# A change to a kernel

A Trainium2 kernel in raw Bass. Each change is traced through the code before it is run; then its result is given, and at the end why.

## The inputs

The reference program's inputs, by name, type and shape:

~~~text
x: float32 [64, 32, 512]
ctx_1024: float32 [64, 257, 512]
mask_Bx1x1xS2_fk0: float32 [64, 1, 1, 257]
L0_xattn_Wq: float32 [512, 512]
L0_xattn_bq: float32 [512]
L0_xattn_Wk: float32 [512, 512]
L0_xattn_bk: float32 [512]
L0_xattn_Wv: float32 [512, 512]
L0_xattn_bv: float32 [512]
L0_xattn_Wo: float32 [512, 512]
L0_xattn_bo: float32 [512]
L0_attn_in_proj_w: float32 [512, 2048]
L0_attn_conv_w: float32 [1024, 1, 4]
L0_attn_conv_b: float32 [1024]
L0_attn_x_proj_w: float32 [1024, 33]
L0_attn_dt_w: float32 [1024]
L0_attn_dt_b: float32 [1024]
L0_attn_A_log: float32 [1024, 16]
L0_attn_D: float32 [1024]
L0_attn_out_proj_w: float32 [1024, 512]
L0_ffn_w1: float32 [2048, 512]
L0_ffn_b1: float32 [2048]
L0_ffn_w2: float32 [512, 2048]
L0_ffn_b2: float32 [512]
~~~

## The kernel

This version passes the check below. Parts that the changes do not touch are left out, as marked.

~~~python
from contextlib import ExitStack
import concourse.bass as bass
from concourse import mybir
P = 128
ALU = mybir.AluOpType
ACT = mybir.ActivationFunctionType
AX = mybir.AxisListType
F32 = mybir.dt.float32
BF16 = mybir.dt.bfloat16
RMAX = bass.bass_isa.ReduceOp.max
B, S, D = 64, 32, 512
KEYS = 257
H, DEPTH = 16, 32
DI, NS, TAPS = 1024, 16, 4
FF = 2048
DC, IC, FC = D // P, DI // P, FF // P
BT = P // S
NT = B // BT
HC = P // DEPTH
KF = 2 * P
TB = 512
QSCALE = float(DEPTH) ** -0.5
NEG = -1.0e9
LN_EPS, Q_EPS = 1e-5, 1e-8
ROUND = 1.5 * 2.0 ** 23
LOWEST = -3.0e38
def wait(engine, semaphore, value):
    if isinstance(value, int) and value <= 0:
        return
    engine.wait_ge(semaphore, value)
def perceiver_kernel(nc, x, ctx_kv, mask, Wq, bq, Wk, bk, Wv, bv, Wo, bo, Win, conv_w, conv_b, Wx,
# ... lines 32 to 35 left out
    vlast_dram = nc.dram_tensor("vlast_dram", [B, D], F32, kind="Internal").ap()
    bcd_dram = nc.dram_tensor("bcd_dram", [2 * NS + 1, P], F32, kind="Internal").ap()
    x2_dram = nc.dram_tensor("x2_dram", [NT * P, D], F32, kind="Internal").ap()
    xn3_dram = nc.dram_tensor("xn3_dram", [P, DC, NT * P], F32, kind="Internal").ap()
    sw2_dram = nc.dram_tensor("sw2_dram", [1, D], F32, kind="Internal").ap()
    with ExitStack() as ctx:
        def sem(name):
            return ctx.enter_context(nc.semaphore(name))
        bank = [ctx.enter_context(nc.psum_tensor(f"bank{i}", [P, 512], F32)) for i in range(8)]
        def keep(name, shape, dt=F32):
            return ctx.enter_context(nc.sbuf_tensor(name, shape, dt))
# ... lines 47 to 50 left out
        def sb(name, shape, dt=F32):
            return first.enter_context(nc.sbuf_tensor(name, shape, dt))
        wq_sb = sb("wq_sb", [P, DC, D])
        wk_sb = sb("wk_sb", [P, DC, D])
        wv_sb = sb("wv_sb", [P, DC, D])
        wo_sb = sb("wo_sb", [P, DC, D])
        win_sb = sb("win_sb", [P, DC, 2 * DI])
# ... lines 58 to 65 left out
        ctx_sb = sb("ctx_sb", [P, 2, D])
        ctxT = sb("ctxT", [P, DC, KF])
        klastT = sb("klastT", [P, DC, B])
        KT = sb("KT", [P, DC, KEYS + 1])
        V = sb("V", [P, 2, 2, D])
# ... lines 71 to 74 left out
        PT = sb("PT", [P, 2, DC, P])
        PTl = sb("PTl", [1, DC, P])
        Qd = sb("Qd", [P, DC, BT, P])
        oT = sb("oT", [P, DC, P])
        soft = sb("soft", [P, 4, DC])
# ... lines 80 to 90 left out
        BC = sb("BC", [P, 2 * NS + 1, P])
        dA = sb("dA", [P, 2, NS * BT, S])
        hb = sb("hb", [P, NS, P])
        xpad = hb[:].rearrange("p n q -> p (n q)")[:, 0:IC * BT * (S + TAPS - 1)].rearrange(
            "p (e s) -> p e s", s=S + TAPS - 1)
        x2 = sb("x2", [P, D])
# ... lines 97 to 100 left out
        def sc(name, shape, dt=F32):
            return second.enter_context(nc.sbuf_tensor(name, shape, dt))
# ... lines 103 to 138 left out
        ctxT_psum = sem("ctxT_psum")
        ctxT_copied = sem("ctxT_copied")
        k_psum = sem("k_psum")
        k_copied = sem("k_copied")
        kcol_copied = sem("kcol_copied")
        v_psum = sem("v_psum")
        v_copied = sem("v_copied")
        qk_psum = sem("qk_psum")
        scored = sem("scored")
# ... lines 148 to 207 left out
        h_maxed = sem("h_maxed")
        hr_step = sem("hr_step")
        hq_ready = sem("hq_ready")
        y_psum = sem("y_psum")
        row_step = sem("row_step")
        row_prep = sem("row_prep")
        xb_ready = sem("xb_ready")
        f_scaled = sem("f_scaled")
        wT_copied_v = sem("wT_copied_v")
        fmax_step = sem("fmax_step")
        o_ready = sem("o_ready")
        x2_loaded = [sem("x2_loaded0"), sem("x2_loaded1")]
        out_stored = [sem("out_stored0"), sem("out_stored1")]
        block = ctx.enter_context(nc.Block())
        SCANS = [{"c": range(0, 4), "d": range(4, 7)},
                 {"a": range(7, 9), "b": range(9, 10), "c": range(10, 13), "d": range(13, 15)},
                 {"a": range(15, 17), "b": range(17, 18), "c": range(18, 21), "d": range(21, 23)},
                 {"a": range(23, 24), "b": range(24, 25), "c": range(25, 27), "d": range(27, 29),
                  "e": range(29, 30), "f": range(30, 32)}]
        DECAYS = {(0, "p"): (0,), (0, "q"): (1,), (0, "d"): (2,), (1, "b"): (3,), (1, "d"): (4,),
                  (2, "b"): (5,), (2, "d"): (6,), (3, "c"): (7,)}
        def schedule(part, engine):
            part.load_context(0)
            part.kv_transpose(0, 0)
            part.load_context(1)
            part.kv_keys(0, 0)
            part.kv_values(0, 0)
            part.ln_q(0)
            part.q_product(0)
            part.q_spread(0)
            def interval(ta, tm, tail, more):
                for b in range(BT):
                    following = ta is not None and (b < BT - 1 or more)
                    g = ta * BT + b if ta is not None else None
                    start = b == 0 and tm is not None
                    def place(name):
                        if tm is not None:
                            part.decays(tm, DECAYS.get((b, name), ()))
                            part.scans(tm, SCANS[b].get(name, ()))
                    if start:
                        part.mamba_pad(tm)
                        if tail:
                            part.mamba_gated(tm - 1)
                    if b == 0 and ta is not None:
                        part.residual(ta)
                    if ta is not None:
                        part.scores(g, ta, b)
                    if start:
                        if tail:
                            part.mamba_out(tm - 1, ta)
                        part.mamba_conv(tm)
                    elif following:
                        part.kv_transpose(g + 1, 0)
                        if not isinstance(g, int) or g + 2 < B:
                            part.load_context(g + 2)
                    place("a")
                    if ta is not None:
                        part.softmax(g)
                    if start:
                        part.mamba_gates(tm)
                        if tail:
                            part.out_sum(tm - 1)
                        part.mamba_bcd(tm, ta)
                        if following:
                            part.kv_transpose(g + 1, ta - 1)
                            if not isinstance(g, int) or g + 2 < B:
                                part.load_context(g + 2)
                        if tail:
                            part.out_norm(tm - 1)
                        part.mamba_keep(tm)
                        part.mamba_dt(tm)
                    place("b")
                    place("p")
                    if following:
                        part.kv_keys(g + 1, ta if b == 0 else 0)
                    place("q")
                    if ta is not None:
                        part.transpose_p(g, following, ta if b == 0 else 0)
                        if following:
                            part.kv_values(g + 1, (b + 1) % 2)
                    if start and tail:
                        part.out_transpose(tm - 1, tm)
                    place("c")
                    if ta is not None:
                        part.weigh_values(g, ta, b)
                        if b == 0 and more:
                            part.ln_q(ta + 1)
                        if b == BT - 1:
                            part.wo_product(ta)
                            if more:
                                part.q_product(ta + 1)
                    place("d")
                    if ta is not None and b == BT - 1:
                        part.x1_write(ta)
                        if more:
                            part.q_spread(ta + 1)
                        place("e")
                        part.mamba_norm(ta)
                        part.mamba_transpose(ta)
                        part.mamba_in(ta)
                    elif b == BT - 1:
                        place("e")
                    place("f")
            interval(0, None, False, True)
            interval(1, 0, False, True)
            with engine.Fori(2, NT - 1) as t:
                interval(t, t - 1, True, True)
            interval(NT - 1, NT - 2, True, False)
            interval(None, NT - 1, True, False)
            part.mamba_gated(NT - 1)
            part.mamba_out(NT - 1, None)
            part.out_sum(NT - 1)
            part.out_norm(NT - 1)
            part.out_transpose(NT - 1, NT - 1)
        class Part:
            def load_context(self, g): pass
            def kv_transpose(self, g, summed): pass
            def kv_keys(self, g, t): pass
            def kv_values(self, g, r): pass
            def ln_q(self, t): pass
            def q_product(self, t): pass
            def q_spread(self, t): pass
            def residual(self, t): pass
            def scores(self, g, t, b): pass
            def softmax(self, g): pass
            def transpose_p(self, g, following, t): pass
            def weigh_values(self, g, t, b): pass
            def wo_product(self, t): pass
            def x1_write(self, t): pass
            def mamba_norm(self, t): pass
            def mamba_transpose(self, t): pass
            def mamba_in(self, t): pass
            def mamba_pad(self, t): pass
            def mamba_conv(self, t): pass
            def mamba_gates(self, t): pass
            def mamba_bcd(self, t, ta): pass
            def mamba_keep(self, t): pass
            def mamba_dt(self, t): pass
            def decays(self, t, chunks): pass
            def scans(self, t, steps): pass
            def mamba_gated(self, t): pass
            def mamba_out(self, t, ta): pass
            def out_sum(self, t): pass
            def out_norm(self, t): pass
            def out_transpose(self, t, now): pass
        def tile_rows(t):
            return bass.ds(t * P, P)
        def wT_in(n):
            return bank[n % 4][:, 0:256].bitcast(BF16).rearrange("p (k q) -> p k q", k=4)
        def wT_out(n):
            if n < FC:
                return w1qT[:, :, n * P:(n + 1) * P]
            j, q = (n - FC) // 4, (n - FC) % 4
            return w2qT[:, 4 * q:4 * (q + 1), j * P:(j + 1) * P]
        def apart(engine):
            engine.sem_inc(passed, 1)
        KV_DMAS, OTHER_DMAS = 7, 12
        @block.sync
        def _(sp):
            with nc.allow_non_contiguous_dma(reason="small vectors, once"):
                sp.dma_start(idf[:], ident_f).then_inc(kv_loaded, 16)
                sp.dma_start(idb[:], ident_b).then_inc(kv_loaded, 16)
                sp.dma_start(ln_out[0:B, 0, :], ctx_kv[:, KEYS - 1, :]).then_inc(last_rows, 16)
                sp.dma_start(wv_sb[:], Wv.rearrange("(c p) n -> p c n", p=P)).then_inc(kv_loaded, 16)
                sp.dma_start(wk_sb[:], Wk.rearrange("(c p) n -> p c n", p=P)).then_inc(kv_loaded, 16)
                for i, v in enumerate((bq, bk, bv)):
                    sp.dma_start(bqkv[:, i, :], v.rearrange("(c p) -> p c", p=P)).then_inc(kv_loaded, 16)
            class Loads(Part):
                def load_context(self, g):
                    wait(sp, ctxT_psum, 2 * g)
                    sp.dma_start(ctx_sb[:], ctx_kv[g, 0:KF, :].rearrange("(h p) d -> p h d", p=P)
                                 ).then_inc(ctx_loaded, 16)
                    wait(sp, mask_scaled, g)
                    sp.dma_start(maskb[:], mask_rows[g].partition_broadcast(P)).then_inc(mask_loaded, 16)
                def transpose_p(self, g, following, t):
                    wait(sp, o_psum, g)
                    sp.dma_start(vlast[:], vlast_dram[bass.ds(g, 1), :]).then_inc(vlast_loaded, 16)
                def ln_q(self, t):
                    wait(sp, xbo_ready, t)
                    wait(sp, ln_done[0], t)
                    sp.dma_start(x_sb[:], x_rows[tile_rows(t), :]).then_inc(x_loaded, 16)
                    if isinstance(t, int) and t == 0:
                        rest_of_setup()
                def mamba_bcd(self, t, ta):
                    wait(sp, bc_loaded, 16 * t)
                    sp.wait_ge(bcd_copied, t + 1)
                    sp.dma_start(bcd_dram, bcd[:]).then_inc(bcd_stored, 16)
                    sp.wait_ge(bcd_stored, 16 * (t + 1))
                    apart(sp)
                    wait(sp, scan_step, 4 * IC * t)
                    sp.dma_start(BC[:], bcd_dram.partition_broadcast(P)).then_inc(bc_loaded, 16)
                def out_sum(self, t):
                    sp.wait_ge(x2_ready, t + 1)
                    apart(sp)
                    sp.dma_start(x2_dram[tile_rows(t), :], x2[:]).then_inc(x2_stored, 16)
                def out_transpose(self, t, now):
                    sp.wait_ge(xn3T_copied, t + 1)
                    apart(sp)
                    sp.dma_start(xn3_dram[:, :, tile_rows(t)], xn3T[:]).then_inc(xn3_stored, 16)
# ... lines 407 to 448 left out
        def _(pe):
# ... lines 450 to 455 left out
            for c in range(DC):
                pe.matmul(bank[1][0:B, :], hb[:, c, 0:B], wv_sb[:, c, :], start=(c == 0), stop=(c == DC - 1))
            for m in range(DC):
                for c in range(DC):
                    last = pe.matmul(bank[2][:, m * B:(m + 1) * B], wk_sb[:, c, m * P:(m + 1) * P], hb[:, c, 0:B],
                                     start=(c == 0), stop=(c == DC - 1))
            last.then_inc(last_psum, 1)
            pe.wait_ge(setup, 2)
            class Products(Part):
                def kv_transpose(self, g, summed):
                    wait(pe, v_copied, 2 * g)
                    pe.wait_ge(ctx_loaded, 16 * (g + 1))
                    for h in range(2):
                        if h == 1:
                            wait(pe, x2_ready, summed)
                        for c in range(DC):
                            last = pe.transpose(bank[h][:, c * P:(c + 1) * P], ctx_sb[:, h, c * P:(c + 1) * P], idf[:])
                        last.then_inc(ctxT_psum, 1)
                def kv_keys(self, g, t):
                    pe.wait_ge(ctxT_copied, 2 * (g + 1))
                    wait(pe, x1_ready, t)
                    for j in range(2):
                        for m in (2 * j, 2 * j + 1):
                            for c in range(DC):
                                last = pe.matmul(bank[2 + j][:, (m % 2) * KF:(m % 2 + 1) * KF],
                                                 wk_sb[:, c, m * P:(m + 1) * P], ctxT[:, c, :],
                                                 start=(c == 0), stop=(c == DC - 1))
                        last.then_inc(k_psum, 1)
                def kv_values(self, g, r):
                    for h in range(2):
                        for c in range(DC):
                            last = pe.matmul(bank[h][:], ctxT[:, c, h * P:(h + 1) * P], wv_sb[:, c, :],
                                             start=(c == 0), stop=(c == DC - 1))
                        last.then_inc(v_psum, 1)
                def scores(self, g, t, b):
                    if b == 0:
                        pe.wait_ge(qd_ready, HC * (t + 1))
                    pe.wait_ge(k_copied, DC * (g + 1))
                    pe.wait_ge(kcol_copied, g + 1)
                    for m in range(DC):
                        if m == 1:
                            wait(pe, o_copied, HC * g)
                        if m >= 2:
                            pe.wait_ge(scored, DC * g + m - 1)
                        pe.matmul(bank[4 + m % 2][:, 0:KEYS], Qd[:, m, b, :], KT[:, m, 0:KEYS],
                                  start=True, stop=True).then_inc(qk_psum, 1)
                def transpose_p(self, g, following, t):
                    pe.wait_ge(p_ready, DC * (g + 1))
                    if following:
                        pe.wait_ge(k_copied, DC * (g + 2))
                    wait(pe, bcd_copied, t)
                    for h in range(2):
                        for m in range(DC):
                            last = pe.transpose(bank[2 + h][:, m * P:(m + 1) * P], Pr[:, m, h * P:(h + 1) * P], idf[:])
                        last.then_inc(pt_psum, 1)
                    for m in range(DC):
                        last = pe.transpose(bank[4][0:1, m * P:(m + 1) * P], Pr[:, m, KF:KEYS], idf[:])
                    last.then_inc(pt_psum, 1)
                def weigh_values(self, g, t, b):
                    r = b % 2
                    pe.wait_ge(v_copied, 2 * (g + 1))
                    pe.wait_ge(pt_copied, 2 * (g + 1))
                    pe.wait_ge(pt1_copied, g + 1)
                    pe.wait_ge(vlast_loaded, 16 * (g + 1))
                    for m in range(DC):
                        o = bank[5][:, m * P:(m + 1) * P]
                        for h in range(2):
                            pe.matmul(o, V[:, r, h, m * P:(m + 1) * P], PT[:, h, m, :], start=(h == 0), stop=False)
                        last = pe.matmul(o, vlast[0:1, m * P:(m + 1) * P], PTl[0:1, m, :], start=False, stop=True)
                    last.then_inc(o_psum, 1)
                def wo_product(self, t):
                    pe.wait_ge(o_copied, HC * BT * (t + 1))
                    for m in range(DC):
                        last = pe.matmul(bank[2][:], oT[:, m, :], wo_sb[:, m, :], start=(m == 0), stop=(m == DC - 1))
                    last.then_inc(wo_psum, 1)
                def q_product(self, t):
                    pe.wait_ge(ln_done[0], t + 1)
                    if isinstance(t, int) and t == 0:
                        pe.wait_ge(k_copied, DC)
                        pe.wait_ge(wq_scaled, 2)
                    for c in range(DC):
                        last = pe.transpose(bank[3][:, c * P:(c + 1) * P], ln_out[:, 0, c * P:(c + 1) * P], idf[:])
                    last.then_inc(xnT_psum, 1)
                    pe.wait_ge(xnT_copied, t + 1)
                    for m in range(DC):
                        for c in range(DC):
                            last = pe.matmul(bank[4][:, m * P:(m + 1) * P], wq_sb[:, c, m * P:(m + 1) * P],
                                             xnT[:, c, :], start=(c == 0), stop=(c == DC - 1))
                    last.then_inc(q_psum, 1)
                def mamba_transpose(self, t):
                    pe.wait_ge(ln_done[1], t + 1)
                    wait(pe, zs_ready, 2 * t)
                    if not (isinstance(t, int) and t < 2):
                        pe.wait_ge(xn3T_copied, t - 1)
                    for c in range(DC):
                        last = pe.transpose(bank[6][:, c * P:(c + 1) * P], ln_out[:, 1, c * P:(c + 1) * P], idf[:])
                    last.then_inc(xn2T_psum, 1)
                def in_product(self, q):
                    for e in range(4):
                        for c in range(DC):
                            n = (4 * q + e) * P
                            last = pe.matmul(bank[7 - q % 2][:, e * P:(e + 1) * P], win_sb[:, c, n:n + P],
                                             xn2T[:, c, :], start=(c == 0), stop=(c == DC - 1))
                    last.then_inc(in_psum, 1)
                def mamba_in(self, t):
                    pe.wait_ge(xn2T_copied, t + 1)
                    self.in_product(0)
                    self.in_product(1)
                def mamba_gates(self, t):
                    for q in (2, 3):
                        pe.wait_ge(xpad_ready, 2 * t + q - 1)
                        self.in_product(q)
                def mamba_bcd(self, t, ta):
                    pe.wait_ge(xs_ready, t + 1)
                    if ta is not None:
                        pe.wait_ge(scored, DC * (ta * BT + 1))
                    for c in range(IC):
                        last = pe.matmul(bank[4][0:2 * NS + 1, 0:P], wx_sb[:, c, :], xs[:, c, :],
                                         start=(c == 0), stop=(c == IC - 1))
                    last.then_inc(bcd_psum, 1)
                def mamba_out(self, t, ta):
                    pe.wait_ge(y_ready, t + 1)
                    pe.wait_ge(v_copied, 2 * (ta * BT + 1) if ta is not None else 2 * B)
                    for c in range(IC):
                        last = pe.matmul(bank[1][:], zs[:, c, :], wout_sb[:, c, :], start=(c == 0), stop=(c == IC - 1))
                    last.then_inc(out_psum, 1)
                def out_transpose(self, t, now):
                    pe.wait_ge(ln_done[2], t + 1)
                    pe.wait_ge(zs_ready, 2 * now + 2)
                    for c in range(DC):
                        last = pe.transpose(bank[6][:, c * P:(c + 1) * P], ln_out[:, 2, c * P:(c + 1) * P], idf[:])
                    last.then_inc(xn3T_psum, 1)
            schedule(Products(), pe)
            pe.wait_ge(xn3T_copied, NT)
            for n in range(2 * FC):
                pe.wait_ge(w_quantised, 1 if n < FC else 2)
                if n >= 4:
                    pe.wait_ge(wT_copied_v if n % 2 else wT_copied, (n - 4) // 2 + 1)
                for k in range(4):
                    src = (w1q[:, n, k * P:(k + 1) * P] if n < FC
                           else w2q[:, (n - FC) // 4, (4 * ((n - FC) % 4) + k) * P:(4 * ((n - FC) % 4) + k + 1) * P])
                    last = pe.transpose(bank[n % 4][:, 64 * k:64 * (k + 1)].bitcast(BF16), src, idb[:])
                last.then_inc(wT_psum, 1)
# ... lines 599 to 613 left out
                    for k in range(FC):
                        last = pe.matmul(bank[r][:], hq[:, r, k, :], w2qT[:, k, :], start=(k == 0), stop=(k == FC - 1))
                    last.then_inc(y_psum, 1)
        @block.scalar
        def _(act):
            act.wait_ge(kv_loaded, 16 * KV_DMAS)
            act.wait_ge(setup_pool, 2)
            class Functions(Part):
                def kv_keys(self, g, t):
                    wait(act, qk_psum, DC * g)
                    for m in range(DC):
                        act.wait_ge(k_psum, 2 * g + m // 2 + 1)
                        act.activation(KT[:, m, 0:KF], bank[2 + m // 2][:, (m % 2) * KF:(m % 2 + 1) * KF],
                                       ACT.Identity, bias=bqkv[:, 1, m:m + 1]).then_inc(k_copied, 1)
                def kv_values(self, g, r):
                    wait(act, o_psum, g - 1)
                    for h in range(2):
                        act.wait_ge(v_psum, 2 * g + h + 1)
                        act.copy(V[:, r, h, :], bank[h][:]).then_inc(v_copied, 1)
                def ln_q(self, t):
                    if isinstance(t, int) and t == 0:
                        act.wait_ge(w_loaded, 16 * OTHER_DMAS)
                        act.activation(A_sb[:], A_sb[:], ACT.Exp).then_inc(setup_act, 1)
                def q_product(self, t):
                    act.wait_ge(xnT_psum, t + 1)
                    wait(act, q_psum, t)
                    act.copy(xnT[:].rearrange("p c q -> p (c q)"), bank[3][:]).then_inc(xnT_copied, 1)
                def softmax(self, g):
                    act.wait_ge(neg_ready, g + 1)
                    for m in range(DC):
                        act.activation(Pr[:, m, :], Pr[:, m, :], ACT.Exp, bias=soft[:, 1, m:m + 1],
                                       accum_out=soft[:, 2, m:m + 1]).then_inc(exp_done, 1)
                def transpose_p(self, g, following, t):
                    act.wait_ge(pt_psum, 3 * g + 2)
                    act.copy(PT[:, 1].rearrange("p m q -> p (m q)"), bank[3][:]).then_inc(pt1_copied, 1)
                def mamba_transpose(self, t):
                    act.wait_ge(xn2T_psum, t + 1)
                    wait(act, in_psum, 4 * t)
                    act.copy(xn2T[:].rearrange("p c q -> p (c q)"), bank[6][:]).then_inc(xn2T_copied, 1)
                def mamba_pad(self, t):
                    wait(act, scan_step, 4 * IC * t)
                    for q in range(2):
                        act.wait_ge(in_psum, 4 * t + q + 1)
                        act.copy(xpad[:, 16 * q:16 * (q + 1), TAPS - 1:],
                                 bank[7 - q][:].rearrange("p (e s) -> p e s", s=S)).then_inc(xpad_ready, 1)
                def mamba_gates(self, t):
                    act.wait_ge(conv_done, TAPS * IC * (t + 1))
                    act.activation(xs[:], xs[:], ACT.Silu).then_inc(xs_ready, 1)
                    wait(act, out_psum, t)
                    for q in range(2):
                        act.wait_ge(in_psum, 4 * t + q + 3)
                        act.activation(zs[:, 4 * q:4 * (q + 1), :].rearrange("p e q -> p (e q)"), bank[7 - q][:],
                                       ACT.Silu).then_inc(zs_ready, 1)
                def mamba_dt(self, t):
                    act.wait_ge(dt_step, 9 * t + 8)
                    act.activation(hb[:, 0:IC, :], dt[:], ACT.Abs).then_inc(dt_act, 1)
                    act.wait_ge(dt_act, 3 * t + 1)
                    act.activation(hb[:, 0:IC, :], hb[:, 0:IC, :], ACT.Exp, scale=-1.0).then_inc(dt_act, 1)
                    act.wait_ge(dt_act, 3 * t + 2)
                    act.activation(hb[:, 0:IC, :], hb[:, 0:IC, :], ACT.Ln, bias=1.0).then_inc(dt_act, 1)
                def decays(self, t, chunks):
                    if 0 in chunks:
                        act.wait_ge(dt_step, 9 * t + 9)
                    for c in chunks:
                        wait(act, scan_step, 4 * IC * t + (4 * (c - 2) + 2 if c >= 2 else 0))
                        for n in range(NS):
                            last = act.activation(
                                dA[:, c % 2, n * BT:(n + 1) * BT, 1:],
                                dt[:, c, :].rearrange("p (b s) -> p b s", s=S)[:, :, 1:],
                                ACT.Exp, scale=A_sb[:, c, n:n + 1])
                        last.then_inc(dA_ready, 1)
                def out_transpose(self, t, now):
                    act.wait_ge(xn3T_psum, t + 1)
                    if not (isinstance(t, int) and t == 0):
                        act.wait_ge(xn3_stored, 16 * t)
                    act.copy(xn3T[:].rearrange("p c q -> p (c q)"), bank[6][:]).then_inc(xn3T_copied, 1)
            schedule(Functions(), act)
            for n in range(0, 2 * FC, 2):
                act.wait_ge(wT_psum, n + 1)
                act.copy(wT_out(n), wT_in(n)).then_inc(wT_copied, 1)
            act.sem_inc(h_ready, 8)
            act.wait_ge(f_scaled, 1)
# ... lines 696 to 707 left out
        def _(pool):
# ... lines 709 to 711 left out
            def rstd(i, t):
                pool.wait_ge(ln_stat[i], 2 * (t + 1))
                apart(pool)
                pool.tensor_scalar(stats[:, i, 8:9], stats[:, i, 7:8], LN_EPS, None, ALU.add).then_inc(ln_rstd[i], 1)
                pool.wait_ge(ln_rstd[i], 2 * t + 1)
                pool.tensor_tensor(stats[:, i, 9:10], stats[:, i, 8:9], consts[:, 0:1], ALU.pow).then_inc(ln_rstd[i], 1)
            class Side(Part):
                def kv_keys(self, g, t):
                    wait(pool, qk_psum, DC * g)
                    wait(pool, scored, DC * g)
                    pool.wait_ge(setup, 2)
                    pool.tensor_copy(KT[:, :, KF:KEYS], klastT[:, :, bass.ds(g, 1)]).then_inc(kcol_copied, 1)
                    pool.wait_ge(mask_loaded, 16 * (g + 1))
                    apart(pool)
                    pool.tensor_scalar(maskn[:], maskb[:], NEG, 1.0, ALU.mult, ALU.mult).then_inc(mask_scaled, 1)
                def ln_q(self, t):
                    rstd(0, t)
                def residual(self, t):
                    if isinstance(t, int):
                        pool.wait_ge(w_loaded, 16 * OTHER_DMAS)
                    pool.wait_ge(x_loaded, 16 * (t + 1))
                    wait(pool, x1_ready, t)
                    pool.tensor_tensor(xbo[:], x_sb[:], bo_sb[:], ALU.add).then_inc(xbo_ready, 1)
                def mamba_norm(self, t):
                    rstd(1, t)
                def mamba_pad(self, t):
                    wait(pool, scan_step, 4 * IC * t)
                    pool.wait_ge(last_psum, 1)
                    apart(pool)
                    pool.memset(xpad[:, :, 0:TAPS - 1], 0.0).then_inc(xpad_zeroed, 1)
                def out_norm(self, t):
                    rstd(2, t)
                def mamba_keep(self, t):
                    wait(pool, x2_stored, 16 * t)
                    wait(pool, ln_done[2], t)
                    pool.wait_ge(x1_ready, t + 1)
                    apart(pool)
                    pool.tensor_copy(x2[:], x1[:]).then_inc(x1_kept, 1)
# ... lines 750 to 760 left out
        def _(dve):
# ... lines 762 to 769 left out
            dve.tensor_tensor(klastT[:], bank[2][:, 0:DC * B].rearrange("p (m b) -> p m b", b=B),
                              bqkv[:, 1, :].unsqueeze(2).broadcast_to([P, DC, B]), ALU.add).then_inc(setup, 1)
            def layernorm(i, t, rows, used, count):
                dve.bn_stats(stats[:, i, 0:6], rows).then_inc(ln_stat[i], 1)
                dve.wait_ge(ln_stat[i], 2 * t + 1)
                apart(dve)
                dve.bn_aggr(stats[:, i, 6:8], stats[:, i, 0:6]).then_inc(ln_stat[i], 1)
                dve.wait_ge(ln_stat[i], 2 * t + 2)
                dve.wait_ge(ln_rstd[i], 2 * (t + 1))
                wait(dve, used, count)
                dve.tensor_scalar(ln_out[:, i, :], rows, stats[:, i, 6:7], stats[:, i, 9:10],
                                  ALU.subtract, ALU.mult).then_inc(ln_done[i], 1)
            class Elementwise(Part):
                def kv_transpose(self, g, summed):
                    wait(dve, v_psum, 2 * g)
                    for h in range(2):
                        dve.wait_ge(ctxT_psum, 2 * g + h + 1)
                        dve.tensor_copy(ctxT[:, :, h * P:(h + 1) * P],
                                        bank[h][:].rearrange("p (c q) -> p c q", q=P)).then_inc(ctxT_copied, 1)
                def ln_q(self, t):
                    dve.wait_ge(x_loaded, 16 * (t + 1))
                    layernorm(0, t, x_sb[:], xnT_psum, t)
                    if isinstance(t, int) and t == 0:
                        dve.wait_ge(w_loaded, 16 * OTHER_DMAS)
                        dve.tensor_scalar(wq_sb[:], wq_sb[:], QSCALE, None, ALU.mult).then_inc(wq_scaled, 1)
                        dve.tensor_scalar(bqkv[:, 0, :], bqkv[:, 0, :], QSCALE, None, ALU.mult).then_inc(wq_scaled, 1)
                        dve.wait_ge(wq_scaled, 2)
                        dve.wait_ge(setup_act, 1)
                        dve.tensor_scalar(A_sb[:], A_sb[:], -1.0, None, ALU.mult).then_inc(setup_own, 1)
                        dve.wait_ge(setup_own, 2)
                def q_spread(self, t):
                    dve.wait_ge(q_psum, t + 1)
                    wait(dve, qk_psum, DC * BT * t)
                    for j in range(HC):
                        rows = slice(j * DEPTH, (j + 1) * DEPTH)
                        dve.tensor_tensor(
                            Qd[rows, :, :, j * S:(j + 1) * S],
                            bank[4][rows, :].rearrange("p (m b q) -> p m b q", m=DC, b=BT),
                            bqkv[rows, 0, :].unsqueeze(2).unsqueeze(3).broadcast_to([DEPTH, DC, BT, S]),
                            ALU.add).then_inc(qd_ready, 1)
                def scores(self, g, t, b):
                    wait(dve, pt_psum, 3 * g)
                    dve.wait_ge(mask_scaled, g + 1)
                    apart(dve)
                    for m in range(DC):
                        dve.wait_ge(qk_psum, DC * g + m + 1)
                        apart(dve)
                        dve.tensor_tensor_reduce(Pr[:, m, :], bank[4 + m % 2][:, 0:KEYS], maskn[:], 1.0, LOWEST,
                                                 ALU.add, ALU.max, soft[:, 0, m:m + 1]).then_inc(scored, 1)
                    dve.wait_ge(scored, DC * (g + 1))
                    dve.tensor_scalar(soft[:, 1, :], soft[:, 0, :], -1.0, None, ALU.mult).then_inc(neg_ready, 1)
                def softmax(self, g):
                    dve.wait_ge(exp_done, DC * (g + 1))
                    dve.reciprocal(soft[:, 3, :], soft[:, 2, :]).then_inc(recip_done, 1)
                    dve.wait_ge(recip_done, g + 1)
                    for m in range(DC):
                        dve.tensor_scalar(Pr[:, m, :], Pr[:, m, :], soft[:, 3, m:m + 1], None, ALU.mult).then_inc(p_ready, 1)
                def transpose_p(self, g, following, t):
                    dve.wait_ge(pt_psum, 3 * g + 1)
                    dve.tensor_copy(PT[:, 0].rearrange("p m q -> p (m q)"), bank[2][:]).then_inc(pt_copied, 1)
                    dve.wait_ge(pt_psum, 3 * g + 3)
                    dve.tensor_copy(PTl[:].rearrange("p m q -> p (m q)"), bank[4][0:1, :]).then_inc(pt_copied, 1)
                def weigh_values(self, g, t, b):
                    dve.wait_ge(o_psum, g + 1)
                    if b == 0:
                        wait(dve, wo_psum, t)
                    for j in range(HC):
                        rows = slice(j * DEPTH, (j + 1) * DEPTH)
                        dve.tensor_tensor(
                            oT[rows, :, b * S:(b + 1) * S],
                            bank[5][rows, :].rearrange("p (m q) -> p m q", m=DC)[:, :, j * S:(j + 1) * S],
                            bqkv[rows, 2, :].unsqueeze(2).broadcast_to([DEPTH, DC, S]), ALU.add).then_inc(o_copied, 1)
                def x1_write(self, t):
                    dve.wait_ge(wo_psum, t + 1)
                    dve.wait_ge(xbo_ready, t + 1)
                    wait(dve, x1_kept, t)
                    dve.tensor_tensor(x1[:], bank[2][:], xbo[:], ALU.add).then_inc(x1_ready, 1)
                def mamba_norm(self, t):
                    dve.wait_ge(x1_ready, t + 1)
                    if isinstance(t, int):
                        dve.wait_ge(vlast_stored, 16)
                    layernorm(1, t, x1[:], xn2T_psum, t)
                def mamba_conv(self, t):
                    dve.wait_ge(xpad_zeroed, t + 1)
                    for half in range(2):
                        for k in range(TAPS):
                            for c in range(4 * half, 4 * half + 4):
                                acc = xs[:, c, :].rearrange("p (b s) -> p b s", s=S)
                                src = xpad[:, c * BT:(c + 1) * BT, TAPS - 1 - k:TAPS - 1 - k + S]
                                tap = convw[:, c, TAPS - 1 - k:TAPS - k]
                                if k == 0:
                                    dve.wait_ge(xpad_ready, 2 * t + half + 1)
                                    dve.tensor_scalar(acc, src, tap, chan[:, 0, c:c + 1],
                                                      ALU.mult, ALU.add).then_inc(conv_done, 1)
                                else:
                                    dve.wait_ge(conv_done, TAPS * IC * t + TAPS * 4 * half + 4 * (k - 1) + c % 4 + 1)
                                    dve.scalar_tensor_tensor(acc, src, tap, acc, ALU.mult, ALU.add).then_inc(conv_done, 1)
                def mamba_bcd(self, t, ta):
                    dve.wait_ge(bcd_psum, t + 1)
                    wait(dve, bcd_stored, 16 * t)
                    dve.tensor_copy(bcd[:], bank[4][0:2 * NS + 1, 0:P]).then_inc(bcd_copied, 1)
                def mamba_dt(self, t):
                    dve.wait_ge(bc_loaded, 16 * (t + 1))
                    wait(dve, dA_ready, IC * t)
                    for c in range(IC):
                        dve.tensor_scalar(dt[:, c, :], BC[:, 2 * NS, :], chan[:, 1, c:c + 1], chan[:, 2, c:c + 1],
                                          ALU.mult, ALU.add).then_inc(dt_step, 1)
                    dve.wait_ge(dt_act, 3 * (t + 1))
                    dve.scalar_tensor_tensor(dt[:], dt[:], 0.0, hb[:, 0:IC, :], ALU.max, ALU.add).then_inc(dt_step, 1)
                    dve.wait_ge(dt_step, 9 * (t + 1))
                    dve.wait_ge(xs_ready, t + 1)
                    dve.tensor_tensor(u[:], dt[:], xs[:], ALU.mult).then_inc(u_ready, 1)
                def scans(self, t, steps):
                    flat = hb[:].rearrange("p n q -> p (n q)")
                    for k in steps:
                        c = k // 4
                        if k == 0:
                            dve.wait_ge(u_ready, t + 1)
                        else:
                            dve.wait_ge(scan_step, 4 * IC * t + k)
                        if k % 4 == 0:
# ... lines 891 to 896 left out
                        elif k % 4 == 2:
                            ins = dve.tensor_tensor(hb[:], hb[:], BC[:, NS:2 * NS, :], ALU.mult)
                        else:
                            ins = dve.tensor_reduce(u[:, c, :], hb[:].rearrange("p n q -> p q n"), AX.X, ALU.add)
                        ins.then_inc(scan_step, 1)
                def mamba_gated(self, t):
                    dve.wait_ge(scan_step, 4 * IC * (t + 1))
                    for c in range(IC):
                        dve.scalar_tensor_tensor(u[:, c, :], xs[:, c, :], chan[:, 3, c:c + 1], u[:, c, :],
                                                 ALU.mult, ALU.add).then_inc(y_step, 1)
                    dve.wait_ge(y_step, IC * (t + 1))
                    dve.wait_ge(zs_ready, 2 * (t + 1))
                    dve.tensor_tensor(zs[:], u[:], zs[:], ALU.mult).then_inc(y_ready, 1)
                def out_sum(self, t):
                    dve.wait_ge(out_psum, t + 1)
                    dve.wait_ge(x1_kept, t + 1)
                    dve.tensor_tensor(x2[:], bank[1][:], x2[:], ALU.add).then_inc(x2_ready, 1)
                def out_norm(self, t):
                    dve.wait_ge(x2_ready, t + 1)
                    layernorm(2, t, x2[:], xn3T_psum, t)
                    dve.wait_ge(ln_done[2], t + 1)
                    dve.tensor_reduce(xmax[:, 1:2], ln_out[:, 2, :], AX.X, ALU.max).then_inc(max_step, 1)
                    dve.wait_ge(max_step, 2 * t + 1)
                    dve.tensor_tensor(xmax[:, 0:1], xmax[:, 0:1], xmax[:, 1:2], ALU.max).then_inc(max_step, 1)
# ... lines 921 to 923 left out
            def step(instruction):
                steps[0] += 1
                instruction.then_inc(fstep, 1)
                dve.wait_ge(fstep, steps[0])
# ... lines 928 to 950 left out
            step(dve.reciprocal(fg[:, 2:3], fg[:, 1:2]))
            step(dve.tensor_scalar(fs[:, 5, :], fs[:, 1, :], fg[:, 1:2], None, ALU.mult))
            step(dve.reciprocal(fs[:, 6, :], fs[:, 5, :]))
            step(dve.tensor_tensor(fs[:, 7, :], fs[:, 0, :], fs[:, 6, :], ALU.mult))
# ... lines 955 to 975 left out
            dve.wait_ge(sw2_loaded, 32)
            dve.tensor_scalar(srow, srow, fg[:, 5:6], None, ALU.mult).then_inc(row_prep, 1)
            dve.wait_ge(row_prep, 1)
            dve.reciprocal(orow[:, 0, :], srow).then_inc(row_prep, 1)
# ... lines 980 to 987 left out
            with dve.Fori(0, NT // 2) as i:
                for r in range(2):
                    dve.wait_ge(hr_step, 2 * i + r + 1)
                    dve.wait_ge(row_step, 2 * i + r + 1)
                    dve.tensor_scalar(hq[:, r], h_sb[:, :, tile_rows(2 * i + r)], ROUND, None,
                                      ALU.subtract).then_inc(hq_ready, 1)
                for r in range(2):
# ... lines 995 to 1000 left out
_INS = ["x", "ctx_1024", "mask_Bx1x1xS2_fk0"] + ["L0_xattn_" + n for n in (
# ... lines 1002 to 1004 left out
def kernel(**inputs):
# ... lines 1006 to 1014 left out
    for name, a in given:
        arrays[f"in_{name}_dram"] = a
        args.append(nc.dram_tensor(f"in_{name}_dram", a.shape, _mybir.dt.from_np(a.dtype), kind="ExternalInput").ap())
    args.append(nc.dram_tensor("out_0_dram", (B, S, D), _mybir.dt.float32, kind="ExternalOutput").ap())
# ... lines 1019 to 1022 left out
~~~

## The check

Each version is built for the chip and then run in the instruction-level simulator with its race detector on. The run must end, and the outputs must be finite and agree with the reference within bounds. A version can fail by a data race, a semaphore race, a deadlock, NaN or inf, wrong values, a read of memory that it has not written, or a refusal by the build. The simulator fills memory that was never written with NaN and refuses most reads of bytes that still belong to an earlier tile.

## Change 1, to the kernel above

~~~diff
--- before.py
+++ after.py
@@ -219,19 +219,20 @@
         x2_loaded = [sem("x2_loaded0"), sem("x2_loaded1")]
         out_stored = [sem("out_stored0"), sem("out_stored1")]
         block = ctx.enter_context(nc.Block())
-        SCANS = [{"c": range(0, 4), "d": range(4, 7)},
-                 {"a": range(7, 9), "b": range(9, 10), "c": range(10, 13), "d": range(13, 15)},
-                 {"a": range(15, 17), "b": range(17, 18), "c": range(18, 21), "d": range(21, 23)},
-                 {"a": range(23, 24), "b": range(24, 25), "c": range(25, 27), "d": range(27, 29),
-                  "e": range(29, 30), "f": range(30, 32)}]
-        DECAYS = {(0, "p"): (0,), (0, "q"): (1,), (0, "d"): (2,), (1, "b"): (3,), (1, "d"): (4,),
-                  (2, "b"): (5,), (2, "d"): (6,), (3, "c"): (7,)}
+        SCANS = [{"p": range(0, 4), "d": range(4, 5)},
+                 {"a": range(5, 6), "b": range(6, 7), "c": range(7, 9), "d": range(9, 12)},
+                 {"a": range(12, 13), "b": range(13, 14), "c": range(14, 16), "d": range(16, 19)},
+                 {"a": range(19, 20), "b": range(20, 21), "c": range(21, 23), "d": range(23, 27),
+                  "e": range(27, 28), "f": range(28, 32)}]
+        DECAYS = {(0, "p"): (0,), (0, "q"): (1,), (1, "b"): (2,), (1, "c"): (3,), (2, "b"): (4,),
+                  (2, "c"): (5,), (3, "b"): (6,), (3, "d"): (7,)}
         def schedule(part, engine):
             part.load_context(0)
             part.kv_transpose(0, 0)
             part.load_context(1)
+            part.kv_values(0, 0, 0)
+            part.kv_values(0, 0, 1)
             part.kv_keys(0, 0)
-            part.kv_values(0, 0)
             part.ln_q(0)
             part.q_product(0)
             part.q_spread(0)
@@ -272,38 +273,44 @@
                             part.kv_transpose(g + 1, ta - 1)
                             if not isinstance(g, int) or g + 2 < B:
                                 part.load_context(g + 2)
+                    place("b")
+                    if following and not start:
+                        part.kv_values(g + 1, (b + 1) % 2, 0)
+                    if ta is not None:
+                        part.transpose_p(g, ta if b == 0 else 0)
+                    if following:
+                        if start:
+                            part.kv_values(g + 1, (b + 1) % 2, 0)
+                        part.kv_values(g + 1, (b + 1) % 2, 1)
+                    place("c")
+                    if ta is not None:
+                        part.weigh_values(g, ta, b)
+                    if start:
                         if tail:
                             part.out_norm(tm - 1)
                         part.mamba_keep(tm)
                         part.mamba_dt(tm)
-                    place("b")
                     place("p")
                     if following:
                         part.kv_keys(g + 1, ta if b == 0 else 0)
                     place("q")
-                    if ta is not None:
-                        part.transpose_p(g, following, ta if b == 0 else 0)
-                        if following:
-                            part.kv_values(g + 1, (b + 1) % 2)
                     if start and tail:
                         part.out_transpose(tm - 1, tm)
-                    place("c")
                     if ta is not None:
-                        part.weigh_values(g, ta, b)
                         if b == 0 and more:
                             part.ln_q(ta + 1)
                         if b == BT - 1:
-                            part.wo_product(ta)
+                            part.wo_product(ta, more)
                             if more:
                                 part.q_product(ta + 1)
                     place("d")
                     if ta is not None and b == BT - 1:
                         part.x1_write(ta)
+                        part.mamba_norm(ta)
+                        part.mamba_transpose(ta)
+                        place("e")
                         if more:
                             part.q_spread(ta + 1)
-                        place("e")
-                        part.mamba_norm(ta)
-                        part.mamba_transpose(ta)
                         part.mamba_in(ta)
                     elif b == BT - 1:
                         place("e")
@@ -323,16 +330,16 @@
             def load_context(self, g): pass
             def kv_transpose(self, g, summed): pass
             def kv_keys(self, g, t): pass
-            def kv_values(self, g, r): pass
+            def kv_values(self, g, r, h): pass
             def ln_q(self, t): pass
             def q_product(self, t): pass
             def q_spread(self, t): pass
             def residual(self, t): pass
             def scores(self, g, t, b): pass
             def softmax(self, g): pass
-            def transpose_p(self, g, following, t): pass
+            def transpose_p(self, g, t): pass
             def weigh_values(self, g, t, b): pass
-            def wo_product(self, t): pass
+            def wo_product(self, t, more): pass
             def x1_write(self, t): pass
             def mamba_norm(self, t): pass
             def mamba_transpose(self, t): pass
@@ -379,7 +386,7 @@
                                  ).then_inc(ctx_loaded, 16)
                     wait(sp, mask_scaled, g)
                     sp.dma_start(maskb[:], mask_rows[g].partition_broadcast(P)).then_inc(mask_loaded, 16)
-                def transpose_p(self, g, following, t):
+                def transpose_p(self, g, t):
                     wait(sp, o_psum, g)
                     sp.dma_start(vlast[:], vlast_dram[bass.ds(g, 1), :]).then_inc(vlast_loaded, 16)
                 def ln_q(self, t):
@@ -472,7 +479,6 @@
                             last = pe.transpose(bank[h][:, c * P:(c + 1) * P], ctx_sb[:, h, c * P:(c + 1) * P], idf[:])
                         last.then_inc(ctxT_psum, 1)
                 def kv_keys(self, g, t):
-                    pe.wait_ge(ctxT_copied, 2 * (g + 1))
                     wait(pe, x1_ready, t)
                     for j in range(2):
                         for m in (2 * j, 2 * j + 1):
@@ -481,12 +487,12 @@
                                                  wk_sb[:, c, m * P:(m + 1) * P], ctxT[:, c, :],
                                                  start=(c == 0), stop=(c == DC - 1))
                         last.then_inc(k_psum, 1)
-                def kv_values(self, g, r):
-                    for h in range(2):
-                        for c in range(DC):
-                            last = pe.matmul(bank[h][:], ctxT[:, c, h * P:(h + 1) * P], wv_sb[:, c, :],
-                                             start=(c == 0), stop=(c == DC - 1))
-                        last.then_inc(v_psum, 1)
+                def kv_values(self, g, r, h):
+                    pe.wait_ge(ctxT_copied, 2 * (g + 1))
+                    for c in range(DC):
+                        last = pe.matmul(bank[h][:], ctxT[:, c, h * P:(h + 1) * P], wv_sb[:, c, :],
+                                         start=(c == 0), stop=(c == DC - 1))
+                    last.then_inc(v_psum, 1)
                 def scores(self, g, t, b):
                     if b == 0:
                         pe.wait_ge(qd_ready, HC * (t + 1))
@@ -499,10 +505,8 @@
                             pe.wait_ge(scored, DC * g + m - 1)
                         pe.matmul(bank[4 + m % 2][:, 0:KEYS], Qd[:, m, b, :], KT[:, m, 0:KEYS],
                                   start=True, stop=True).then_inc(qk_psum, 1)
-                def transpose_p(self, g, following, t):
+                def transpose_p(self, g, t):
                     pe.wait_ge(p_ready, DC * (g + 1))
-                    if following:
-                        pe.wait_ge(k_copied, DC * (g + 2))
                     wait(pe, bcd_copied, t)
                     for h in range(2):
                         for m in range(DC):
@@ -523,15 +527,17 @@
                             pe.matmul(o, V[:, r, h, m * P:(m + 1) * P], PT[:, h, m, :], start=(h == 0), stop=False)
                         last = pe.matmul(o, vlast[0:1, m * P:(m + 1) * P], PTl[0:1, m, :], start=False, stop=True)
                     last.then_inc(o_psum, 1)
-                def wo_product(self, t):
+                def wo_product(self, t, more):
                     pe.wait_ge(o_copied, HC * BT * (t + 1))
+                    if more:
+                        pe.wait_ge(k_copied, DC * BT * (t + 1) + DC // 2)
                     for m in range(DC):
                         last = pe.matmul(bank[2][:], oT[:, m, :], wo_sb[:, m, :], start=(m == 0), stop=(m == DC - 1))
                     last.then_inc(wo_psum, 1)
                 def q_product(self, t):
                     pe.wait_ge(ln_done[0], t + 1)
+                    pe.wait_ge(k_copied, DC * (BT * t + 1))
                     if isinstance(t, int) and t == 0:
-                        pe.wait_ge(k_copied, DC)
                         pe.wait_ge(wq_scaled, 2)
                     for c in range(DC):
                         last = pe.transpose(bank[3][:, c * P:(c + 1) * P], ln_out[:, 0, c * P:(c + 1) * P], idf[:])
@@ -625,11 +631,10 @@
                         act.wait_ge(k_psum, 2 * g + m // 2 + 1)
                         act.activation(KT[:, m, 0:KF], bank[2 + m // 2][:, (m % 2) * KF:(m % 2 + 1) * KF],
                                        ACT.Identity, bias=bqkv[:, 1, m:m + 1]).then_inc(k_copied, 1)
-                def kv_values(self, g, r):
+                def kv_values(self, g, r, h):
                     wait(act, o_psum, g - 1)
-                    for h in range(2):
-                        act.wait_ge(v_psum, 2 * g + h + 1)
-                        act.copy(V[:, r, h, :], bank[h][:]).then_inc(v_copied, 1)
+                    act.wait_ge(v_psum, 2 * g + h + 1)
+                    act.copy(V[:, r, h, :], bank[h][:]).then_inc(v_copied, 1)
                 def ln_q(self, t):
                     if isinstance(t, int) and t == 0:
                         act.wait_ge(w_loaded, 16 * OTHER_DMAS)
@@ -643,7 +648,7 @@
                     for m in range(DC):
                         act.activation(Pr[:, m, :], Pr[:, m, :], ACT.Exp, bias=soft[:, 1, m:m + 1],
                                        accum_out=soft[:, 2, m:m + 1]).then_inc(exp_done, 1)
-                def transpose_p(self, g, following, t):
+                def transpose_p(self, g, t):
                     act.wait_ge(pt_psum, 3 * g + 2)
                     act.copy(PT[:, 1].rearrange("p m q -> p (m q)"), bank[3][:]).then_inc(pt1_copied, 1)
                 def mamba_transpose(self, t):
@@ -781,7 +786,7 @@
                                   ALU.subtract, ALU.mult).then_inc(ln_done[i], 1)
             class Elementwise(Part):
                 def kv_transpose(self, g, summed):
-                    wait(dve, v_psum, 2 * g)
+                    wait(dve, k_psum, 2 * g)
                     for h in range(2):
                         dve.wait_ge(ctxT_psum, 2 * g + h + 1)
                         dve.tensor_copy(ctxT[:, :, h * P:(h + 1) * P],
@@ -824,7 +829,7 @@
                     dve.wait_ge(recip_done, g + 1)
                     for m in range(DC):
                         dve.tensor_scalar(Pr[:, m, :], Pr[:, m, :], soft[:, 3, m:m + 1], None, ALU.mult).then_inc(p_ready, 1)
-                def transpose_p(self, g, following, t):
+                def transpose_p(self, g, t):
                     dve.wait_ge(pt_psum, 3 * g + 1)
                     dve.tensor_copy(PT[:, 0].rearrange("p m q -> p (m q)"), bank[2][:]).then_inc(pt_copied, 1)
                     dve.wait_ge(pt_psum, 3 * g + 3)
~~~

### Trace

1. The diff, hunk by hunk.
- `SCANS`, `DECAYS`: 32 scan steps and 8 decay chunks move between places (hb, u, dA; `scan_step`, `dA_ready`).
- Prologue: `kv_values(0,0,0)` and `(0,0,1)` now precede `kv_keys(0,0)` (banks 0-3, ctxT).
- Interval body: `kv_values` and `transpose_p` move ahead of `kv_keys`; `out_norm`, `mamba_keep` and `mamba_dt` move behind `weigh_values`; `mamba_norm` and `mamba_transpose` move ahead of `q_spread`.
- `Part` and `Loads`: signatures only.
- PE: `ctxT_copied` wait moves to `kv_values`, which is split per h; `transpose_p` loses its `k_copied` wait; `wo_product` and `q_product` gain `k_copied` waits (banks 2, 3).
- ACT: `kv_values` per h; `transpose_p` signature.
- DVE: ctxT overwrite waits on `k_psum` instead of `v_psum`.

2. Decay and scan places. `scan_step` is counted from 4*IC*t. Chunk 2 at (1,b) needs 2 and has 6. Chunk 3 at (1,c) needs 6 and has 7. Chunk 4 at (2,b) needs 10 and has 13. Chunk 5 at (2,c) needs 14 and has 14. Chunk 6 at (3,b) needs 18 and has 20. Chunk 7 at (3,d) needs 22 and has 23. Scans of chunks 2 to 7 start at k=8 (1,c), 12 (2,a), 16 (2,d), 20 (3,b), 24 (3,d), 28 (3,f); each stands after the decays of its chunk. Chunks 0 and 1 are made at (0,p) and (0,q), and k=0 stands in (0,p), after `place` issues decays first. Lines 891 to 896 are left out, so the dA wait itself is not printed. The placement raises no cycle.

3. ctxT. Values(g) and then keys(g) read it, both on PE. Does `wait(dve, k_psum, 2 * g)` cover both? Matmuls complete in program order per the Trainium skill's TensorE page, and `k_psum` = 2g comes from the last key matmul of g-1, issued after both value products. Closed. The PE read is guarded in `kv_values` by `ctxT_copied >= 2 * (g + 1)`, and `kv_keys(g)` follows on the same queue.

4. Banks 0 and 1. `kv_transpose(g+1)` waits `v_copied >= 2*(g+1)`. The h=0 value product waits for both ctxT copies, so DVE has finished reading banks 0 and 1. At a start, `mamba_out` fills bank 1 and `kv_transpose` waits `x2_ready` before h=1. Closed.

5. Banks 2 and 3. Without the old wait, can `transpose_p(g)` overwrite K(g) before ACT copies it? `scores(g)` on the same PE queue already waited `k_copied >= DC * (g + 1)`. Can it overwrite the wo product in bank 2? At b=0 its `p_ready` wait comes from DVE's `softmax(g)`, issued after DVE itself waited `x1_ready >= t + 1` in `mamba_norm`. Closed. `kv_keys(g+1)` then overwrites the transposed P; PE's `weigh_values(g)` stands before it and waits `pt_copied >= 2*(g+1)` and `pt1_copied >= g+1`. Closed.

6. `wo_product(t)` writes bank 2 while it holds K of item 4(t+1). For t=0, `k_copied >= 16 + 2 = 18` covers m=0,1 of item 4, which are bank 2. `q_product(1)` waits 4*(4+1)=20, so bank 3 is copied too. For `q_product(0)` the wait is 4, the old value. ACT's `kv_keys` stands ahead of these in its order. Closed.

7. Engine order in the first two intervals. Interval 0, g=0: SP `load_context(2)` waits `mask_scaled >= 2`, given by Pool `kv_keys(1)`, which waits `qk_psum` and `scored` at 4. Pool has only `residual(0)` before it, whose `x_loaded` came from the prologue. SP then loads vlast. No cycle. Interval 1, g=4, start without tail: `load_context(6)` waits `mask_scaled >= 6`, from Pool `kv_keys(5)`. Ahead of that on Pool stands `mamba_keep(0)`, which needs `x1_ready >= 1`, already met. No cycle.

8. First trip of the Fori, t=2, so ta=2, tm=1, tail=True, b=0, g=8. Which waits cross the moved `out_norm`?
- SP order: `mamba_bcd(1)`, `load_context(10)`, `transpose_p(8)`. `load_context(10)` holds `wait(sp, mask_scaled, g)`, that is 10, before the mask DMA. `transpose_p(8)` issues vlast only after that.
- `mask_scaled` rises once in each Pool `kv_keys(x)`. Items 0 to 8 give 9. The tenth comes from `kv_keys(9)`.
- Pool order: `out_norm(0)`, `mamba_keep(1)`, then `kv_keys(9)`. `out_norm(0)` is `rstd(2, 0)`, with `pool.wait_ge(ln_stat[i], 2 * (t + 1))`, that is 2.
- `ln_stat[2]` rises in DVE's `layernorm(2, 0, ...)`. DVE order is now `transpose_p(8)`, `weigh_values(8)`, `out_norm(0)`. `weigh_values(8)` waits `o_psum >= 9`.
- `o_psum` 9 comes from PE `weigh_values(8)`, which waits `vlast_loaded >= 16 * (g + 1)` = 144.
- `vlast_loaded` 144 needs the ninth vlast DMA, in SP's `transpose_p(8)`, behind the `mask_scaled` wait.

9. Is there an exit from this chain? SP waits on Pool, Pool on DVE, DVE on PE, PE on SP. Could SP have issued vlast earlier? `load_context(g + 2)` in the start branch sits before `transpose_p` in `schedule`, and both run on the one `sp` stream. Could earlier vlast loads provide 144? Items 0 to 7 give 128. Could `mask_scaled` be one higher than counted? The wait for item 10 protects maskb of item 9, whose scaling is exactly the missing instruction. `ln_stat[2]` is zero at this point, since no `out_norm` has run. The left-out parts of SP and Pool are not touched by the diff, and the printed users of `mask_scaled` and `vlast_loaded` form the whole protocol. No exit is seen.

10. Did the old order close it? There DVE's `out_norm` stood before `transpose_p(g)`, so it did not depend on o, and Pool could reach `kv_keys(9)`. The moved block, not the counts, creates the cycle. It is independent of timing.

11. Remaining places. `mamba_dt` behind `weigh_values` needs `bc_loaded`, from SP `mamba_bcd`, which precedes `load_context`; that closes. `mamba_norm` before `q_spread` is taken in the same relative order on PE, ACT, Pool and DVE; `q_spread` still waits `q_psum`, and bank 4 is not overwritten until `qd_ready`. Closed.

12. Weighing. The bank and ctxT handoffs hold. The one fault is the cycle of step 8, certain on any schedule at the first interval with a tail. Intervals 0 and 1 run clean before it. The forecast is that the run stops with SP, Pool, DVE and PE each waiting.

Verdict before the run: it deadlocks (chance of passing: 3 in 100).

### Result

The version deadlocked.

~~~text
DeadlockException: Deadlock detected!
simulate(): machine quiescent with 41 timeline(s) still parked — deadlock:
  core 0 I-1400: parked on SemWait { wait: SyncWait { sync_type: semaphore, id: 118, ant_name: Some("vlast_loaded"), wait_mode: sem_ge_reg, wait_value: None, wait_reg: Some("PE_tmp_1397") }, receive_overhead_ns: 29 }
  core 0 I-3008: parked on SemWait { wait: SyncWait { sync_type: semaphore, id: 166, ant_name: Some("dt_step"), wait_mode: sem_ge_reg, wait_value: None, wait_reg: Some("Activation_tmp_3005") }, receive_overhead_ns: 8 }
  core 0 I-4060: parked on SemWait { wait: SyncWait { sync_type: semaphore, id: 147, ant_name: Some("ln_stat2"), wait_mode: sem_ge_reg, wait_value: None, wait_reg: Some("Pool_tmp_4057") }, receive_overhead_ns: 8 }
[cut]
~~~

## Trying a fix

Step 8 found it: I-1400 on `vlast_loaded` is PE's link, I-4060 on `ln_stat2` is Pool's. I-3008, ACT on `dt_step`, hangs behind DVE's stalled `weigh_values(8)`. The message is cut. Issuing `transpose_p` before `load_context` on SP breaks the cycle and preserves the moved `out_norm`.

~~~diff
--- before.py
+++ after.py
@@ -272,6 +272,4 @@
                         if following:
                             part.kv_transpose(g + 1, ta - 1)
-                            if not isinstance(g, int) or g + 2 < B:
-                                part.load_context(g + 2)
                     place("b")
                     if following and not start:
@@ -282,4 +280,6 @@
                         if start:
                             part.kv_values(g + 1, (b + 1) % 2, 0)
+                            if not isinstance(g, int) or g + 2 < B:
+                                part.load_context(g + 2)
                         part.kv_values(g + 1, (b + 1) % 2, 1)
                     place("c")
~~~

SP now issues vlast for item 8 before waiting for `mask_scaled` 10, so PE, DVE and Pool can advance to `kv_keys(9)`. Only `Loads` implements `load_context`; its guards and order among items stay, and item 10 is first needed at the next `b`. The moved scans and bank handoffs were never run past the stall, and lines 891 to 896 are unseen, so a hidden second fault remains possible. Chance of passing: 85 in 100.

The patched version passed the check.

The run confirms that the cycle is gone and that no second fault shows in this check; the patched version was not run on a chip. The patch cures the fault and keeps the moved blocks in their places. In the start branch the context load now stands behind `wait(sp, o_psum, g)`. That adds no new dependency: its own wait on `ctxT_psum` is met by `kv_transpose(g + 1)`, which PE issues after `weigh_values(g - 1)`.

## Why change 1 failed

The deciding rule comes from the code: each queue meets its waits in program order, so a wait that cannot be met also holds back every load issued after it. Before the change the same SP order was safe, because `out_norm` stood ahead of `transpose_p` and `weigh_values` and needed no new `o_psum`. A chip would hang too (not run). The Trainium skill's page "Debugging Trainium Hangs" names an unsatisfiable set of semaphore waits as a usual cause.

The trace in hindsight. The forecast was right, and steps 8 and 9 decided it. The counts of step 8 hold on a recount. Step 9 asserts that the left-out parts of SP and Pool offer no exit, and the deadlock bears this out. Step 1 overcounts the moves: decay chunks 0 and 1 and scan steps 4, 30 and 31 keep their places in the tables; nothing rests on this. Step 2 leaves the dA wait open because its lines are not printed. The patched version leaves the scan places, the ctxT wait and the bank handoffs unchanged, so this check raises nothing against them.

To carry over. When a block moves past another on one queue or several, follow every wait it now stands behind. Include loads that sit on the DMA-issuing queue behind an unrelated prefetch, and begin with the first loop trip in which the moved block is active.
